# A change to a kernel

A Trainium2 kernel in raw Bass. Each change is traced through the code before it is run; then its result is given, and at the end why.

## The inputs

The reference program's inputs, by name, type and shape:

~~~text
x: float32 [2, 256, 256]
ctx_1024: float32 [2, 4096, 256]
mask_1x1xSxS2_bk1: bool [1, 1, 256, 4096]
L0_xattn_w_q: float32 [256, 256]
L0_xattn_b_q: float32 [256]
L0_xattn_w_k: float32 [256, 256]
L0_xattn_b_k: float32 [256]
L0_xattn_w_v: float32 [256, 256]
L0_xattn_b_v: float32 [256]
L0_xattn_w_o: float32 [256, 256]
L0_xattn_b_o: float32 [256]
L0_attn_Wq: float32 [256, 256]
L0_attn_Wk: float32 [256, 256]
L0_attn_Wv: float32 [512, 256]
L0_attn_Wg: float32 [512, 256]
L0_attn_Wo: float32 [256, 512]
L0_attn_gnorm_w: float32 [128]
L0_ffn_gate_w: float32 [256, 8]
L0_ffn_gate_b: float32 [8]
L0_ffn_expert_w: float32 [8, 256, 256]
L0_ffn_expert_b: float32 [8, 256]
~~~

## The kernel

This version passes the check below. Parts that the changes do not touch are left out, as marked.

~~~python
from contextlib import ExitStack, contextmanager
import numpy as np
import concourse.bass as bass
from concourse import mybir
F32 = mybir.dt.float32
BF16 = mybir.dt.bfloat16
I32 = mybir.dt.int32
U8 = mybir.dt.uint8
U16 = mybir.dt.uint16
ALU = mybir.AluOpType
ACT = mybir.ActivationFunctionType
AXX = mybir.AxisListType.X
AXXY = mybir.AxisListType.XY
P = 128
NB = 2
NQ = 256
D = 256
NKEY = 4096
NBLK = NKEY // P
NH, DK = 16, 16
QT = NQ // P
TT = NB * QT
KIN = D // P
KB = 7
CH = KB * P
HC = CH // 2
G = 4
NG = NH // G
STAGES = NB * NG
E1 = DK + 1
PADV = 32
VROW = NH * E1 + PADV - E1
NCH = 5
W0_OWN = NBLK - KB * (NCH - 1)
K_PART = (0, 1, 2, 0, 1, 0)
Q_PART = (0, 0, 0, 1, 1, 2)
NPROD = len(K_PART)
MROW = NPROD * DK
KROWS = MROW + 3
HF = P // DK
# ... lines 41 to 45 left out
NE = 8
# ... lines 47 to 49 left out
TILES = QT * G
NT = STAGES * TILES
# ... lines 52 to 58 stand in the diff
    for m in range(NT):
        st, i = divmod(m, TILES)
# ... lines 61 to 63 left out
TILE_STEP = tile_steps()
TILES_AT = {n: [m for m in range(NT) if TILE_STEP[m] == n] for n in range(-1, NU)}
# ... lines 66 to 75 stand in the diff
    XB_USES += [("rows", ROWS_AT[n_])] if n_ in ROWS_AT and ROWS_AT[n_] > 1 else []
# ... lines 77 to 90 stand in the diff
         ("y", 2), ("y", 3), ("w", 1), ("n3", 2), ("n3", 3), ("w", 2), ("w", 3)]
SIDES = [("ro", 0), ("ro", 1), ("logit", 0), ("logit", 1), ("bias", 0), ("ro", 2), ("ro", 3), ("bias", 1),
         ("logit", 2), ("logit", 3), ("bias", 2), ("bias", 3)]
TURN_AT = {what: n for n, what in enumerate(TURNS)}
SIDE_AT = {what: n for n, what in enumerate(SIDES)}
TB, SIDE = 0, 2
AT_BANKS = (0, 1, 5, 6)
# ... lines 98 to 101 left out
PAIR_BANKS = (5, 6, 1, 7)
RET_BANKS = (1, 7, 3, 4)
class Chunk:
    def __init__(self, sems, it, loop):
        self.sems, self.it, self.loop = sems, it, loop
    def __getitem__(self, name):
        return self.sems[name]
    def at(self, name, n):
        return self.sems[name], (self.it * PER[name] + n if self.loop else n)
def build(nc, a):
    with ExitStack() as ctx:
# ... lines 113 to 116 left out
        ident = sb("ident", [P, P])
        identb = sb("identb", [P, P], BF16)
        ones = sb("ones", [P, P])
        onesb = sb("onesb", [3, 512], BF16)
        x_in = sb("x_in", [P, TT, D])
        xbo = sb("xbo", [P, TT, D])
        xn = sb("xn", [P, TT, D])
        xnT = sb("xnT", [P, KIN, TT * P])
        wq = sb("wq", [P, KIN, D])
        wk = sb("wk", [P, KIN, D])
        wv = sb("wv", [P, KIN, D])
        wo = sb("wo", [P, KIN, D])
        bq = sb("bq", [P, KIN])
        bq4 = sb("bq4", [P, KIN])
        bk = sb("bk", [P, KIN])
        bv = sb("bv", [P, KIN])
        bo_row = sb("bo_row", [P, D])
# ... lines 134 to 140 left out
        index = sb("index", [1, NCH])
        code = sb("code", [1, 2, NCH])
        blocks = sb("blocks", [P, NBLK])
        flags = sb("flags", [P, 2, NBLK])
        wnd = sb("wnd", [1, 12, NCH])
        first_of = sb("first_of", [1, NCH])
        chunk_list = sb("chunk_list", [1, NCH], I32)
        n_more = sb("n_more", [1, 1], I32)
        only_first = sb("only_first", [1, 1], I32)
        pad_row = sb("pad_row", [1, NCH])
# ... lines 151 to 157 left out
        ctxT = sb("ctxT", [P, NB, KIN, CH])
# ... lines 159 to 162 left out
        kpart = sb("kpart", [P, KIN, 3, CH], BF16)
        kstack = sb("kstack", [P, NB, NH, CH], BF16)
        qstack = sb("qstack", [P, NH, NB, NQ], BF16)
        vals = sb("vals", [P, NB, KB, VROW])
# ... lines 167 to 178 left out
        stats = sb("stats", [P, TT, 6])
# ... lines 180 to 195 left out
        qpart = prob_room[:, 0:KIN * 3 * TT * P // 2].bitcast(BF16).rearrange("p (f c t) -> p f c t", f=KIN, c=3)
        q_rest = prob_room[:, KIN * 3 * TT * P // 2:KIN * 3 * TT * P // 2 + KIN * TT * P].rearrange("p (f t) -> p f t", f=KIN)
        ctx_loop = w_late[:, 0:NB * KIN * CH].rearrange("p (b f k) -> p b f k", b=NB, f=KIN)
# ... lines 199 to 215 left out
        at_tok = late2[:, 0:TT * D].rearrange("p (t c) -> p t c", t=TT)
        y_tok = late2[:, 1024:1024 + TT * NV].rearrange("p (t c) -> p t c", t=TT)
# ... lines 218 to 224 stand in the diff
            dve_post out_written settled windows_added""".split()
        s = {n: sem(n) for n in names}
        mask_loaded = [sem(f"mask_loaded{t}") for t in range(QT)]
        last = Chunk({n: sem(n) for n in PER}, 0, False)
        loop_sems = {n: sem(f"loop_{n}") for n in PER}
        block = ctx.enter_context(nc.Block())
        def settle(eng):
# ... lines 232 to 242 stand in the diff
        def _(sp):
# ... lines 244 to 256 stand in the diff
                sp.dma_start(mask_k[:, :, :], a["maskT"][bass.ds(first * P, CH), :].rearrange("(t p) q -> p t q", p=P)
# ... lines 258 to 312 stand in the diff
            loops_done(sp, more)
            settle(sp)
            load_masks(last, first)
            window(last, True)
            for t in range(TT):
                sp.wait_ge(s["pair_read"], NE * (t + 1))
                sp.dma_start(a["out"][t * P:(t + 1) * P, :], x_in[:, t, :]).then_inc(s["out_written"], 16)
            sp.wait_ge(s["out_written"], 16 * TT)
        @block.gpsimd
        def _(pool):
            constants = ((onesb[:, :], 1.0), (ones[:, :], 1.0), (acc[:, :, :, :], 0.0), (mrun[:, :, :], FLOOR_NEG), (vals[:, :, :, :], 1.0))
# ... lines 324 to 330 stand in the diff
                pool.tensor_copy(pad[:, :], which).then_inc(c["pad_taken"], 1)
                pool.wait_ge(*c.at("pad_taken", 1))
# ... lines 333 to 335 left out
                pool.wait_ge(*c.at("k_cut", 2))
                settle(pool)
                for kt in range(1, KB):
                    keys = slice(kt * P, (kt + 1) * P)
# ... lines 340 to 346 left out
            def window(c, late):
                for st in range(STAGES):
                    pool.wait_ge(*c.at("alpha_ready", st + 1))
                    settle(pool)
                    pool.tensor_tensor(acc[:, st, :, :], acc[:, st, :, :],
                                       alpha[:, st % 4, :].unsqueeze(2).to_broadcast([P, TILES, E1]), ALU.mult).then_inc(c["scaled"], 1)
                    if late and st == 2:
                        pool.wait_ge(s["w_loaded"], 16)
                        pool.wait_ge(s["x_loaded"], 16 * TT)
                        for t in range(TT):
                            pool.tensor_tensor(xbo[:, t, :], x_in[:, t, :], bo_row[:, :], ALU.add).then_inc(s["xbo_ready"], 1)
            with each_window(pool, more) as c:
                hide_rest(c, pads[:, bass.ds(c.it + 1, 1)])
                window(c, False)
                settle(pool)
            hide_rest(last, pads[:, 0:1])
# ... lines 363 to 388 stand in the diff
                if n >= 2:
                    if c.loop:
                        settle(pe)
                    pe.wait_ge(*release(c, *PAIRS[n - 2]))
                return A0 + 2 * (n % 2)
            def keys(c, n, tile):
                b, f = divmod(n, KIN)
# ... lines 396 to 442 stand in the diff
                    pe.wait_ge(*c.at("hide_first", 2))
                    if masked:
                        pe.wait_ge(*c.at("hide_rest", 1))
                pair = take_pair(c, "m", m)
                h = G * g + j
                for half_ in range(2):
                    out = bank[:, pair + half_, 0:HC]
                    hides = masked or half_ == 0
                    mm = pe.matmul(out, qstack[0:MROW, h, b, qt * P:(qt + 1) * P], kstack[0:MROW, b, h, half_ * HC:(half_ + 1) * HC],
                                   start=True, stop=not hides, skip_group_check=True)
                    if masked:
                        mm = pe.matmul(out, identb[:, :], hide_q[:, qt, half_ * HC:(half_ + 1) * HC], start=False, stop=True, skip_group_check=True)
                    elif half_ == 0:
                        pe.matmul(out[:, 0:P], identb[:, :], hide_q[:, qt, 0:P], start=False, stop=True, skip_group_check=True)
                mm.then_inc(c["max_ready"], 1)
            def take_last_bank(c, kind, st):
                n = XB_AT[kind, st]
                if n:
                    if c.loop:
                        settle(pe)
                    kind, st = XB_USES[n - 1]
                    pe.wait_ge(*c.at("mrows_ready" if kind == "rows" else "combined", st + 1))
            def turn_rows(c, st):
                pe.wait_ge(*c.at("max_cut", st + 1))
                take_last_bank(c, "rows", st)
                for qt in range(QT):
                    mm = pe.transpose(xbank_b[0:3 * G, qt * P:(qt + 1) * P],
                                      mpart[:, st % 2, qt, :, :].rearrange("p c h -> p (c h)"), identb[:, :])
                mm.then_inc(c["rows_turned"], 1)
            def turn_outputs(c, st):
                pe.wait_ge(*c.at("outT_ready", st + 1))
                take_last_bank(c, "out", st)
                for qt in range(QT):
                    mm = pe.transpose(bank[:, XB, qt * P:(qt + 1) * P], outT[:, st % 2, qt * P:(qt + 1) * P], ident[:, :])
                mm.then_inc(c["out_turned"], 1)
            def scores(c, u, jj, masked):
                st, kt = divmod(u, KB)
                b, g = divmod(st, NG)
                n = 2 * u + jj
# ... lines 482 to 488 stand in the diff
                    h = G * g + 2 * jj + hh
                    mm = pe.matmul(out[:, hh * NQ:(hh + 1) * NQ], kstack[0:KROWS, b, h, kt * P:(kt + 1) * P], qstack[0:KROWS, h, b, :],
                                   start=(hh == 0 or not hides), stop=not hides, skip_group_check=True)
                if hides:
                    mm = pe.matmul(out, identb[:, :], hide_k[:, kt, :].unsqueeze(1).to_broadcast([P, 2, NQ]),
                                   start=False, stop=True, skip_group_check=True)
                mm.then_inc(c["score_ready"], 1)
            def weighted(c, u):
# ... lines 497 to 501 left out
                for j in range(G):
                    e = (G * g + j) * E1
                    mm = pe.matmul(bank[32 * j:32 * j + PADV, OB, 0:NQ], vals[:, b, kt, e:e + PADV],
                                   prob[:, (2 * u + j // 2) % PROBS, (j % 2) * NQ:(j % 2 + 1) * NQ], start=(kt == 0), stop=(kt == KB - 1),
# ... lines 506 to 529 stand in the diff
                    st, kt = divmod(n, KB)
# ... lines 531 to 536 left out
                    if tiles:
                        max_tile(c, tiles.pop(0), masked)
# ... lines 539 to 545 stand in the diff
                    if n in ROWS_AT:
                        turn_rows(c, ROWS_AT[n])
                    if tail and n == AT_TURNED:
                        pe.wait_ge(*c.at("max_read", NT))
# ... lines 550 to 736 left out
            for pr in range(1, 4):
# ... lines 738 to 765 stand in the diff
                act.wait_ge(*c.at("k_ready", n + 1))
                if n >= 2:
                    if c.loop:
                        settle(act)
                    act.wait_ge(*c.at(f"k_stacked{n - 2}", 96))
# ... lines 771 to 794 stand in the diff
                    if c.loop:
                        settle(act)
                    act.wait_ge(*c.at(f"mrows_loaded{st % 2}", 16 * (st // 2)))
                act.copy(mrows[:, st % 2, :], xbank_b[0:3 * G, 0:NQ]).then_inc(c["mrows_ready"], 1)
                act.wait_ge(*c.at("diff_ready", st + 1))
# ... lines 800 to 804 left out
            def outputs_out(c, st):
                act.wait_ge(*c.at("prob_used", KB * (st + 1)))
# ... lines 807 to 810 left out
                act.copy(outT[:, st % 2, :], bank[:, OB, 0:NQ]).then_inc(c["outT_ready"], 1)
            def exps(c, n):
                u, jj = divmod(n, 2)
                act.wait_ge(*c.at("score_ready", n + 1))
                if jj == 0 and u >= 3:
                    if c.loop:
# ... lines 817 to 823 stand in the diff
                assert TURNS[len(takes)] == (kind, t)
                act.wait_ge(s["turned"], len(takes) + 1)
                act.activation(out, src, ACT.Identity if "bias" in how else ACT.Copy, **how).then_inc(s["turn_taken"], 1)
# ... lines 827 to 829 left out
            def take_at(t):
                act.wait_ge(s["turned"], TURN_AT["at", t] + 1)
                act.activation(xnT[:, 0, t * P:(t + 1) * P], bank[:, turn_bank("at", t), 0:P], ACT.Identity, bias=bv[:, 0:1]).then_inc(s["at_half"], 1)
# ... lines 833 to 847 stand in the diff
                    if n and n % KB == 0:
# ... lines 849 to 854 stand in the diff
                        take_at(1)
# ... lines 856 to 860 left out
            def take_v(t):
                act.wait_ge(s["proj_ready"], 3 * t + 2)
                act.copy(v_tok[:, t, :], bank[:, 3, :]).then_inc(s["v_taken"], 1)
# ... lines 864 to 921 left out
        def _(dve):
# ... lines 923 to 928 left out
            def pre(ins, wait=True):
                then("dve_pre", ins, wait)
# ... lines 931 to 942 left out
            def normalize(which, src, tiles, done, between=()):
                t0, m = tiles[0], len(tiles)
                for t in tiles:
                    then(which, dve.bn_aggr(moments[:, t, :], stats[:, t, :]), t == tiles[-1])
                then(which, dve.tensor_scalar(nw[:, 0, 0:m], moments[:, t0:t0 + m, 1], EPS, None, ALU.add))
                rsqrt(which, nw[:, 0, 0:m], nw[:, 1, 0:m], nw[:, 2, 0:m], nw[:, 3, 0:m], between)
                for t in tiles:
                    dve.tensor_scalar(xn[:, t, :], src[:, t, :], moments[:, t, 0:1], nw[:, 3, t - t0:t - t0 + 1],
                                      ALU.subtract, ALU.mult).then_inc(s[done], 1)
            def layernorms(which, src, tiles, done, between=()):
                for t in tiles:
                    then(which, dve.bn_stats(stats[:, t, :], src[:, t, :]), t == tiles[-1])
                normalize(which, src, tiles, done, between)
# ... lines 956 to 961 stand in the diff
            starts = code[:, 1, :]
# ... lines 963 to 968 left out
            pre(dve.tensor_tensor(sums3.rearrange("p (c k) -> p c k", c=NBLK), quads[:, :, 0, :], quads[:, :, 1, :], ALU.add))
# ... lines 970 to 978 stand in the diff
                return row[:, 0:W0_OWN], row[:, W0_OWN:].rearrange("p (w k) -> p w k", k=KB)
            low, rest = windows_of(0)
            pre(dve.tensor_reduce(wnd[:, 0, 0:1], low, AXX, ALU.max), False)
            pre(dve.tensor_reduce(wnd[:, 0, 1:NCH], rest, AXX, ALU.max))
# ... lines 983 to 1006 stand in the diff
                def link(ins, wait=True):
                    done[0] += 1
                    ins.then_inc(c["dve_chain"], 1)
                    if wait:
                        dve.wait_ge(*c.at("dve_chain", done[0]))
                def keys_cut(n):
                    f = n % KIN
                    pair = A0 + 2 * (PAIR_AT["k", n] % 2)
                    rest = k_rest[:, n % 2, :]
                    dve.wait_ge(*c.at("k_hi", n + 1))
# ... lines 1017 to 1032 stand in the diff
                    dve.wait_ge(*c.at("max_ready", m + 1))
                    dve.tensor_reduce(cneg[:, st % 2, i:i + 1], bank[:, pair:pair + 2, 0:HC], AXXY, ALU.max, negate=True).then_inc(c["max_read"], 1)
                    if i == TILES - 1:
                        dve.wait_ge(*c.at("max_read", m + 1))
                        new_maximum(st)
                def new_maximum(st):
# ... lines 1039 to 1045 left out
                    dve.tensor_tensor(mdiff[:, st % 2, :], mnew[:, :], mrun[:, st, :], ALU.subtract).then_inc(c["diff_ready"], 1)
# ... lines 1047 to 1051 left out
                    link(dve.tensor_tensor(mrest[:, :, :], mv, mp[:, :, 0, :], ALU.subtract), wait=False)
                    link(dve.tensor_tensor(mp[:, :, 1, :], mv, mp[:, :, 0, :], ALU.subtract))
                    dve.tensor_tensor(mp[:, :, 2, :], mrest[:, :, :], mp[:, :, 1, :], ALU.subtract).then_inc(c["max_cut"], 1)
                    dve.wait_ge(*c.at("diff_ready", st + 1))
                    link(dve.tensor_copy(mrun[:, st, :], mnew[:, :]))
                def combine(st):
                    dve.wait_ge(*c.at("scaled", st + 1))
                    if c.loop:
                        settle(dve)
                    dve.wait_ge(*c.at("out_turned", st + 1))
# ... lines 1062 to 1081 stand in the diff
                    if n in OUT_AT:
                        combine(OUT_AT[n])
# ... lines 1084 to 1269 left out
~~~

## The check

Each version is built for the chip and then run in the instruction-level simulator with its race detector on. The run must end, and the outputs must be finite and agree with the reference within bounds. A version can fail by a data race, a semaphore race, a deadlock, NaN or inf, wrong values, a read of memory that it has not written, or a refusal by the build. The simulator fills memory that was never written with NaN and refuses most reads of bytes that still belong to an earlier tile.

## Change 1, to the kernel above

~~~diff
--- before.py
+++ after.py
@@ -52,7 +52,7 @@
 NU = STAGES * KB
 NVP = 4
 PROBS = 6
-WARM_UP = 24
+WARM_UP, WARM_AGAIN, WARM_LAST = 12, 6, 12
 FIRST_TILES = 12
 def tile_steps():
     out = []
@@ -66,10 +66,12 @@
 LAST_TILE = [TILE_STEP[st * TILES + TILES - 1] for st in range(STAGES)]
 ROWS_AT = {LAST_TILE[st] + 3: st for st in range(1, STAGES)}
 OUT_AT = {KB * (st + 1) + 1: st for st in range(STAGES - 1)}
-FIRST = [("k", 0), ("q", 0), ("k", 1)] + [("m", m) for m in range(8)] + [("k", 2), ("m", 8), ("m", 9), ("k", 3)]
-PAIRS = FIRST + [("m", m) for m in range(10, NT)]
+LATER = {4: ("k", 3), 14: ("v", 0), 18: ("v", 1)}
+PAIRS = [("k", 0), ("k", 1)] + [("m", m) for m in range(8)] + [("k", 2)] + [("m", m) for m in range(8, FIRST_TILES)]
+for n_ in range(NU):
+    PAIRS += [("m", m) for m in TILES_AT[n_]] + ([LATER[n_]] if n_ in LATER else [])
 PAIR_AT = {what: n for n, what in enumerate(PAIRS)}
-A0, S0, OB, XB = 0, 4, 6, 7
+A0, QB, S0, OB, XB = 0, 2, 4, 6, 7
 XB_USES = [("rows", 0), ("rows", 1)]
 for n_ in range(NU):
     XB_USES += [("out", OUT_AT[n_])] if n_ in OUT_AT else []
@@ -77,14 +79,14 @@
 XB_USES += [("out", STAGES - 1)]
 XB_AT = {what: n for n, what in enumerate(XB_USES)}
 AT_TURNED = 46
-DVE_CHAIN = 6 + 5 * STAGES
-PER = {"k_ready": 4, "k_hi": 4, "k_taken": 4, "k_cut": 4, "xnT_ready": 1, "xnT_evac": 2, "q_ready": KIN, "q_hi": KIN,
-       "q_taken": KIN, "q_cut": KIN, "v_ready": 8, "v_evac": 8, "max_ready": NT, "max_read": NT, "diff_ready": STAGES,
+DVE_CHAIN = 5 * STAGES
+PER = {"k_ready": 4, "k_hi": 4, "k_taken": 4, "k_mid": 4, "k_cut": 4, "v_ready": NVP + 2, "v_evac": NVP + 2,
+       "max_ready": NT, "max_read": NT, "diff_ready": STAGES,
        "max_cut": STAGES, "alpha_ready": STAGES, "rows_turned": STAGES, "mrows_ready": STAGES, "score_ready": 2 * NU,
        "prob_ready": 2 * NU, "prob_used": NU, "outT_ready": STAGES, "out_turned": STAGES, "scaled": STAGES,
        "combined": STAGES, "hide_first": 2, "hide_rest": 1, "pad_taken": 1, "masks_loaded": 32, "ctx_loaded0": 16, "ctx_loaded1": 16,
        "mrows_loaded0": 8 * STAGES, "mrows_loaded1": 8 * STAGES,
-       "k_stacked0": 96, "k_stacked1": 96, "k_stacked2": 96, "k_stacked3": 96, "q_stacked0": 96, "q_stacked1": 96,
+       "k_stacked0": 96, "k_stacked1": 96, "k_stacked2": 96, "k_stacked3": 96,
        "dve_chain": DVE_CHAIN}
 TURNS = [("at", 0), ("at", 1), ("n2", 0), ("n2", 1), ("at", 2), ("at", 3), ("qk", 0), ("n2", 2), ("qk", 1),
          ("n2", 3), ("qk", 2), ("qk", 3), ("y", 0), ("y", 1), ("n3", 0), ("n3", 1), ("w", 0),
@@ -218,7 +220,7 @@
         bank = ctx.enter_context(nc.psum_tensor("bank", [P, 8, 512], F32))
         xbank_b = bank[:, XB, :].bitcast(BF16)
         names = """x_loaded index_loaded wk_loaded wq_loaded wv_loaded w_loaded wo_loaded late_loaded const_ready ident_ready ones_loaded
-            wq_ready dve_pre xn_ready seen_ready seen_summed list_ready clear_ready pad_ready pad_spread pad_copied
+            bias_loaded wq_ready xnT_ready xnT_evac q_ready q_hi q_taken q_mid q_cut q_stacked0 q_stacked1 rest_ready dve_pre xn_ready seen_ready seen_summed list_ready clear_ready pad_ready pad_spread pad_copied
             xbo_ready at_ready at_half o_ready x1_taken n2_ready n3_ready turned turn_taken
             proj_ready v_taken tanh_ready rope_read rope_ready gated_ready att_ready att_done ret_ready
             sq_ready y_ready side_ready side_taken neg_max exp_ready w_ready pair_ready pair_read
@@ -232,11 +234,10 @@
             eng.sem_inc(s["settled"], 1)
         @contextmanager
         def each_window(eng, count):
-            with eng.Fori(0, 2) as twos:
-                with eng.If(twos * 2 < count):
-                    with eng.Fori(0, 2) as ones_:
-                        with eng.If(twos * 2 + ones_ < count):
-                            yield Chunk(loop_sems, twos * 2 + ones_, True)
+            with eng.If(count > 0):
+                with eng.Fori(0, NCH - 1) as it:
+                    with eng.If(it < count):
+                        yield Chunk(loop_sems, it, True)
         def loops_done(eng, count):
             eng.wait_ge(s["windows_added"], count + 1)
         @block.sync
@@ -244,13 +245,16 @@
             for t in range(QT):
                 sp.dma_start(mask_all[:, t, :], a["mask"][t * P:(t + 1) * P, :]).then_inc(mask_loaded[t], 16)
             sp.dma_start(index[:, :], a["index"]).then_inc(s["index_loaded"], 16)
+            sp.dma_start(bq[:, :], a["bq"]).then_inc(s["bias_loaded"], 16)
+            sp.dma_start(bk[:, :], a["bk"]).then_inc(s["bias_loaded"], 16)
+            sp.dma_start(wk[:, :, :], a["wk"].rearrange("(c p) n -> p c n", p=P)).then_inc(s["wk_loaded"], 16)
             sp.wait_ge(s["const_ready"], 1)
             sp.dma_start(kstack[MROW:KROWS, :, :, :].rearrange("r b h k -> r (b h k)").rearrange("r (n k) -> r n k", k=512),
                          onesb[:, :].unsqueeze(1).to_broadcast([3, NB * NH * CH // 512, 512])).then_inc(s["ones_loaded"], 16)
-            def load_ctx(c, first, tile):
-                for b in range(NB):
-                    sp.dma_start(tile[:, b, :, :], a["ctxT"][b, :, bass.ds(first * P, CH)].rearrange("(f p) k -> p f k", p=P)
-                                 ).then_inc(c[f"ctx_loaded{b}"], 16)
+            sp.dma_start(wv[:, :, :], a["wv"].rearrange("(c p) n -> p c n", p=P)).then_inc(s["wv_loaded"], 16)
+            def load_ctx(c, b, first, tile):
+                sp.dma_start(tile[:, b, :, :], a["ctxT"][b, :, bass.ds(first * P, CH)].rearrange("(f p) k -> p f k", p=P)
+                             ).then_inc(c[f"ctx_loaded{b}"], 16)
             def load_masks(c, first):
                 sp.dma_start(mask_q[:, :, :], a["mask"][:, bass.ds(first * P, CH)].rearrange("(t p) k -> p t k", p=P)
                              ).then_inc(c["masks_loaded"], 16)
@@ -258,55 +262,67 @@
                              ).then_inc(c["masks_loaded"], 16)
             def stack_keys(c, n):
                 b, f = divmod(n, KIN)
-                sp.wait_ge(*c.at("k_cut", n + 1))
-                for i, part in enumerate(K_PART):
-                    sp.dma_start(kstack[DK * i:DK * (i + 1), b, f * HF:(f + 1) * HF, :], kpart[:, f, part, :]).then_inc(c[f"k_stacked{n}"], 16)
-            def stack_queries(c, f):
-                sp.wait_ge(*c.at("q_cut", f + 1))
-                for i, part in enumerate(Q_PART):
-                    sp.dma_start(qstack[DK * i:DK * (i + 1), f * HF:(f + 1) * HF, :, :].rearrange("r h b q -> r h (b q)"),
-                                 qpart[:, f, part, :]).then_inc(c[f"q_stacked{f}"], 16)
+                for part, ready in enumerate(("k_hi", "k_mid", "k_cut")):
+                    sp.wait_ge(*c.at(ready, n + 1))
+                    for i in range(NPROD):
+                        if K_PART[i] == part:
+                            sp.dma_start(kstack[i:MROW:NPROD, b, f * HF:(f + 1) * HF, :], kpart[:, f, part, :]).then_inc(c[f"k_stacked{n}"], 16)
+            def stack_queries(f):
+                for part, ready in enumerate(("q_hi", "q_mid", "q_cut")):
+                    sp.wait_ge(s[ready], f + 1)
+                    for i in range(NPROD):
+                        if Q_PART[i] == part:
+                            sp.dma_start(qstack[i:MROW:NPROD, f * HF:(f + 1) * HF, :, :].rearrange("r h b q -> r h (b q)"),
+                                         qpart[:, f, part, :]).then_inc(s[f"q_stacked{f}"], 16)
             def load_rows(c, st):
                 b, g = divmod(st, NG)
                 sp.wait_ge(*c.at("mrows_ready", st + 1))
                 sp.dma_start(qstack[MROW:KROWS, G * g:G * g + G, b, :], mrows[:, st % 2, :]).then_inc(c[f"mrows_loaded{st % 2}"], 16)
             def window(c, late):
                 stack_keys(c, 0)
-                stack_queries(c, 0)
                 stack_keys(c, 1)
-                stack_queries(c, 1)
                 if late:
                     sp.dma_start(w_ret[:, :, :], a["w_ret"].rearrange("(c p) n -> p c n", p=P)).then_inc(s["late_loaded"], 16)
                     sp.dma_start(w_reto[:, :, :], a["w_reto"].rearrange("(c p) n -> p c n", p=P)).then_inc(s["late_loaded"], 16)
                 load_rows(c, 0)
                 stack_keys(c, 2)
+                load_rows(c, 1)
                 stack_keys(c, 3)
-                load_rows(c, 1)
+                load_rows(c, 2)
                 if late:
+                    sp.dma_start(wo[:, :, :], a["wo"].rearrange("(c p) n -> p c n", p=P)).then_inc(s["wo_loaded"], 16)
+                    sp.dma_start(bv[:, :], a["bv"]).then_inc(s["wo_loaded"], 16)
                     sp.dma_start(w_gate[:, :, :], a["w_gate"].rearrange("(c p) n -> p c n", p=P)).then_inc(s["late_loaded"], 16)
                     sp.dma_start(b_exp[:, :], a["b_exp"]).then_inc(s["late_loaded"], 16)
                     sp.dma_start(rope[:, :, :, :], a["rope"]).then_inc(s["late_loaded"], 16)
                     sp.dma_start(decay[:, :, :], a["decay"]).then_inc(s["late_loaded"], 16)
                     sp.dma_start(gn[:, :], a["gn"].rearrange("(p a) -> p a", a=1)).then_inc(s["late_loaded"], 16)
                     sp.dma_start(gb_row[:, :], a["gb"].rearrange("(a n) -> a n", a=1).to_broadcast([P, NE])).then_inc(s["late_loaded"], 16)
+                load_rows(c, 3)
+                load_rows(c, 4)
+                if late:
                     sp.wait_ge(*c.at("k_taken", 4))
-                    sp.wait_ge(*c.at("v_evac", 8))
+                    sp.wait_ge(*c.at("v_evac", NVP + 2))
                     sp.dma_start(w_exp[0], a["w_exp"][:, 0:P, :].rearrange("e p n -> p e n")).then_inc(s["late_loaded"], 16)
                     sp.wait_ge(*c.at("k_stacked2", 96))
                     sp.wait_ge(*c.at("k_stacked3", 96))
                     sp.dma_start(w_exp[1], a["w_exp"][:, P:2 * P, :].rearrange("e p n -> p e n")).then_inc(s["late_loaded"], 16)
-                for st in range(2, STAGES):
+                for st in range(5, STAGES):
                     load_rows(c, st)
             sp.wait_ge(s["list_ready"], 1)
             first = sp.value_load(chunk_list[0:1, 0:1], min_val=0, max_val=NBLK - KB)
-            load_ctx(last, first, ctxT)
-            sp.wait_ge(s["list_ready"], 3)
+            load_ctx(last, 0, first, ctxT)
+            stack_queries(0)
+            load_ctx(last, 1, first, ctxT)
+            stack_queries(1)
+            sp.wait_ge(s["rest_ready"], 1)
             more = sp.value_load(n_more[0:1, 0:1], min_val=0, max_val=NCH - 1)
             with each_window(sp, more) as c:
                 loops_done(sp, c.it)
                 settle(sp)
                 nxt = sp.value_load(chunk_list[0:1, bass.ds(c.it + 1, 1)], min_val=0, max_val=NBLK - KB)
-                load_ctx(c, nxt, ctx_loop)
+                for b in range(NB):
+                    load_ctx(c, b, nxt, ctx_loop)
                 load_masks(c, nxt)
                 window(c, False)
                 settle(sp)
@@ -324,7 +340,7 @@
             for where, value in constants:
                 pool.memset(where, value).then_inc(s["const_ready"], 1)
             pool.wait_ge(s["const_ready"], 5)
-            pool.wait_ge(s["list_ready"], 3)
+            pool.wait_ge(s["list_ready"], 2)
             more = pool.value_load(n_more[0:1, 0:1], min_val=0, max_val=NCH - 1)
             pool.wait_ge(s["pad_copied"], 1)
             def hide_rest(c, which):
@@ -363,26 +379,40 @@
             window(last, True)
         @block.tensor
         def _(pe):
+            def warm_up(count):
+                for _ in range(count):
+                    pe.matmul(bank[:, OB, 0:P], ones[:, :], ones[:, :], start=True, stop=True)
             pe.wait_ge(s["const_ready"], 2)
-            pe.wait_ge(s["ident_ready"], 16 + 1)
-            for _ in range(WARM_UP):
-                pe.matmul(bank[:, OB, 0:P], ident[:, :], ident[:, :], start=True, stop=True)
+            warm_up(WARM_UP)
+            pe.wait_ge(s["ident_ready"], 16)
+            for t in range(TT):
+                pe.wait_ge(s["xn_ready"], t + 1)
+                for f in range(KIN):
+                    mm = pe.transpose(bank[:, S0 + f, t * P:(t + 1) * P], xn[:, t, f * P:(f + 1) * P], ident[:, :])
+            mm.then_inc(s["xnT_ready"], 1)
+            warm_up(WARM_AGAIN)
+            pe.wait_ge(s["wq_ready"], 2)
+            pe.wait_ge(s["xnT_evac"], KIN)
+            def queries(f):
+                for i in range(KIN):
+                    mm = pe.matmul(bank[:, QB + f, :], wq[:, i, f * P:(f + 1) * P], xnT[:, i, :], start=(i == 0), stop=(i == KIN - 1))
+                mm.then_inc(s["q_ready"], 1)
+            queries(0)
             pe.wait_ge(s["seen_ready"], 2)
             pe.matmul(bank[0:1, XB, 0:2 * NBLK], ones[:, 0:1], flags[:, :, :].rearrange("p a b -> p (a b)"),
                       start=True, stop=True).then_inc(s["seen_summed"], 1)
-            for _ in range(WARM_UP):
-                pe.matmul(bank[:, OB, 0:P], ident[:, :], ident[:, :], start=True, stop=True)
-            pe.wait_ge(s["list_ready"], 3)
+            queries(1)
+            pe.wait_ge(s["list_ready"], 2)
             more = pe.value_load(n_more[0:1, 0:1], min_val=0, max_val=NCH - 1)
+            pe.wait_ge(s["pad_ready"], 1)
+            pe.matmul(bank[:, OB, 0:NCH], ones[0:1, :], pad_row[:, :], start=True, stop=True).then_inc(s["pad_spread"], 1)
             pe.wait_ge(s["clear_ready"], 1)
             clear = pe.value_load(only_first[0:1, 0:1], min_val=0, max_val=1)
-            pe.wait_ge(s["pad_ready"], 1)
-            pe.matmul(bank[:, OB, 0:NCH], ones[0:1, :], pad_row[:, :], start=True, stop=True).then_inc(s["pad_spread"], 1)
             def release(c, kind, n):
                 if kind == "k":
                     return c.at("k_taken", n + 1)
-                if kind == "q":
-                    return c.at("q_taken", KIN)
+                if kind == "v":
+                    return c.at("v_evac", NVP + n + 1)
                 return c.at("max_read", n + 1)
             def take_pair(c, kind, n):
                 n = PAIR_AT[kind, n]
@@ -396,47 +426,36 @@
                 pe.wait_ge(s["wk_loaded"], 32)
                 pe.wait_ge(*c.at(f"ctx_loaded{b}", 16))
                 pair = take_pair(c, "k", n)
+                if n == 1:
+                    pe.wait_ge(s["q_taken"], KIN)
                 for h in range(2):
                     for i in range(KIN):
                         mm = pe.matmul(bank[:, pair + h, 0:HC], wk[:, i, f * P:(f + 1) * P], tile[:, b, i, h * HC:(h + 1) * HC],
                                        start=(i == 0), stop=(i == KIN - 1))
                 mm.then_inc(c["k_ready"], 1)
-            def queries(c):
-                for t in range(TT):
-                    pe.wait_ge(s["xn_ready"], t + 1)
-                    for f in range(KIN):
-                        mm = pe.transpose(bank[:, S0 + f, t * P:(t + 1) * P], xn[:, t, f * P:(f + 1) * P], ident[:, :])
-                mm.then_inc(c["xnT_ready"], 1)
-                pe.wait_ge(s["wq_ready"], 1)
-                pair = take_pair(c, "q", 0)
-                pe.wait_ge(*c.at("xnT_evac", KIN))
-                for f in range(KIN):
+            def value_blocks(c, b, blocks, out, tile):
+                for k in blocks:
                     for i in range(KIN):
-                        mm = pe.matmul(bank[:, pair + f, :], wq[:, i, f * P:(f + 1) * P], xnT[:, i, :], start=(i == 0), stop=(i == KIN - 1))
-                    mm.then_inc(c["q_ready"], 1)
+                        mm = pe.matmul(out[:, (k - blocks[0]) * D:(k - blocks[0] + 1) * D], tile[:, b, i, k * P:(k + 1) * P], wv[:, i, :],
+                                       start=(i == 0), stop=(i == KIN - 1))
+                mm.then_inc(c["v_ready"], 1)
             def values(c, n, tile):
-                b, k2 = divmod(n, NVP)
-                pe.wait_ge(*c.at(f"ctx_loaded{b}", 16))
                 if n == 0:
                     pe.wait_ge(s["wv_loaded"], 16)
+                    pe.wait_ge(s["xnT_evac"], KIN)
                 if n >= 2:
-                    if c.loop:
-                        settle(pe)
                     pe.wait_ge(*c.at("v_evac", n - 1))
-                for k in range(2 * k2, min(2 * k2 + 2, KB)):
-                    for i in range(KIN):
-                        mm = pe.matmul(bank[:, S0 + n % 2, (k % 2) * D:(k % 2 + 1) * D], tile[:, b, i, k * P:(k + 1) * P], wv[:, i, :],
-                                       start=(i == 0), stop=(i == KIN - 1))
-                mm.then_inc(c["v_ready"], 1)
+                value_blocks(c, 0, range(2 * n, min(2 * n + 2, KB)), bank[:, S0 + n % 2, :], tile)
+            def later_values(c, n, tile):
+                pair = take_pair(c, "v", n)
+                value_blocks(c, 1, range(4 * n, min(4 * n + 4, KB)), bank[:, pair:pair + 2, :].rearrange("p b k -> p (b k)"), tile)
             def max_tile(c, m, masked):
                 st, i = divmod(m, TILES)
                 b, g = divmod(st, NG)
                 qt, j = divmod(i, G)
                 if i == 0:
+                    pe.wait_ge(s[f"q_stacked{g // 2}"], 96)
                     pe.wait_ge(*c.at(f"k_stacked{2 * b + g // 2}", 96))
-                    if c.loop:
-                        settle(pe)
-                    pe.wait_ge(*c.at(f"q_stacked{g // 2}", 96))
                     if c.loop:
                         settle(pe)
                 if m == 0:
@@ -482,7 +501,7 @@
                 if n >= 2:
                     pe.wait_ge(*c.at("prob_ready", n - 1))
                 else:
-                    pe.wait_ge(*c.at("v_evac", 2 * NVP))
+                    pe.wait_ge(*c.at("v_evac", NVP))
                 out = bank[:, S0 + jj, :]
                 hides = masked or kt == 0
                 for hh in range(2):
@@ -506,24 +525,20 @@
                                    tile_position=(0, 32 * j), skip_group_check=True)
                 mm.then_inc(c["prob_used"], 1)
             def window(c, tile, masked, tail):
+                if tail:
+                    warm_up(WARM_LAST)
                 keys(c, 0, tile)
-                queries(c)
                 keys(c, 1, tile)
                 values(c, 0, tile)
                 values(c, 1, tile)
-                for n in range(4):
-                    max_tile(c, 2 * n, masked)
-                    max_tile(c, 2 * n + 1, masked)
-                    values(c, 2 + n, tile)
-                values(c, 6, tile)
+                values(c, 2, tile)
+                values(c, 3, tile)
+                for m in range(8):
+                    max_tile(c, m, masked)
+                keys(c, 2, tile)
                 turn_rows(c, 0)
-                keys(c, 2, tile)
-                max_tile(c, 8, masked)
-                max_tile(c, 9, masked)
-                values(c, 7, tile)
-                keys(c, 3, tile)
-                max_tile(c, 10, masked)
-                max_tile(c, 11, masked)
+                for m in range(8, FIRST_TILES):
+                    max_tile(c, m, masked)
                 pe.wait_ge(s["pad_copied"], 1)
                 pe.wait_ge(s["ones_loaded"], 16)
                 for n in range(NU):
@@ -539,7 +554,12 @@
                     scores(c, n, 1, masked)
                     for m in tiles:
                         max_tile(c, m, masked)
+                    if n in LATER:
+                        kind, i = LATER[n]
+                        (keys if kind == "k" else later_values)(c, i, tile)
                     if n:
+                        if n == NU // NB + 1:
+                            pe.wait_ge(*c.at("v_evac", NVP + 2))
                         weighted(c, n - 1)
                     if n in OUT_AT:
                         turn_outputs(c, OUT_AT[n])
@@ -738,28 +758,27 @@
                 pair(3, pr)
         @block.scalar
         def _(act):
-            for t in range(TT):
-                act.dma_start(x_in[:, t, :], a["x"][t * P:(t + 1) * P, :]).then_inc(s["x_loaded"], 16)
+            act.dma_start(x_in[:, :, :], a["x"].rearrange("(t p) c -> p t c", p=P)).then_inc(s["x_loaded"], 16)
             act.dma_start(ident[:, :], a["ident"]).then_inc(s["ident_ready"], 16)
-            act.dma_start(bk[:, :], a["bk"]).then_inc(s["wk_loaded"], 16)
-            act.dma_start(wk[:, :, :], a["wk"].rearrange("(c p) n -> p c n", p=P)).then_inc(s["wk_loaded"], 16)
-            act.dma_start(bq[:, :], a["bq"]).then_inc(s["wq_loaded"], 16)
             act.dma_start(wq[:, :, :], a["wq"].rearrange("(c p) n -> p c n", p=P)).then_inc(s["wq_loaded"], 16)
-            act.dma_start(wv[:, :, :], a["wv"].rearrange("(c p) n -> p c n", p=P)).then_inc(s["wv_loaded"], 16)
+            act.dma_start(bo_row[:, :], a["bo"].rearrange("(a n) -> a n", a=1).to_broadcast([P, D])).then_inc(s["w_loaded"], 16)
             act.wait_ge(s["ident_ready"], 16)
             act.copy(identb[:, :], ident[:, :]).then_inc(s["ident_ready"], 1)
-            act.dma_start(bo_row[:, :], a["bo"].rearrange("(a n) -> a n", a=1).to_broadcast([P, D])).then_inc(s["w_loaded"], 16)
-            act.dma_start(wo[:, :, :], a["wo"].rearrange("(c p) n -> p c n", p=P)).then_inc(s["wo_loaded"], 16)
-            act.dma_start(bv[:, :], a["bv"]).then_inc(s["wo_loaded"], 16)
-            act.wait_ge(s["wq_loaded"], 32)
+            act.wait_ge(s["bias_loaded"], 32)
+            act.wait_ge(s["wq_loaded"], 16)
             act.mul(bq4[:, :], bq[:, :], DK ** -0.5).then_inc(s["wq_ready"], 1)
             act.mul(wq[:, :, :], wq[:, :, :], DK ** -0.5).then_inc(s["wq_ready"], 1)
             act.wait_ge(s["wq_ready"], 2)
+            act.wait_ge(s["xnT_ready"], 1)
+            for f in range(KIN):
+                act.copy(xnT[:, f, :], bank[:, S0 + f, :]).then_inc(s["xnT_evac"], 1)
+            for f in range(KIN):
+                act.wait_ge(s["q_ready"], f + 1)
+                act.activation(qpart[:, f, 0, :], bank[:, QB + f, :], ACT.Identity, bias=bq4[:, f:f + 1]).then_inc(s["q_hi"], 1)
             act.wait_ge(s["pad_spread"], 1)
             act.copy(pads[:, :], bank[:, OB, 0:NCH]).then_inc(s["pad_copied"], 1)
-            act.wait_ge(s["list_ready"], 3)
+            act.wait_ge(s["list_ready"], 2)
             more = act.value_load(n_more[0:1, 0:1], min_val=0, max_val=NCH - 1)
-            act.wait_ge(s["wk_loaded"], 32)
             act.wait_ge(s["const_ready"], 5)
             def keys_high(c, n):
                 f = n % KIN
@@ -771,24 +790,20 @@
                 pair = A0 + 2 * (PAIR_AT["k", n] % 2)
                 act.activation(kpart[:, f, 0, :].rearrange("p (h k) -> p h k", h=2), bank[:, pair:pair + 2, 0:HC], ACT.Identity,
                                bias=bk[:, f:f + 1]).then_inc(c["k_hi"], 1)
-            def queries_high(c):
-                act.wait_ge(*c.at("xnT_ready", 1))
-                for f in range(KIN):
-                    act.copy(xnT[:, f, :], bank[:, S0 + f, :]).then_inc(c["xnT_evac"], 1)
-                pair = A0 + 2 * (PAIR_AT["q", 0] % 2)
-                for f in range(KIN):
-                    act.wait_ge(*c.at("q_ready", f + 1))
-                    act.activation(qpart[:, f, 0, :], bank[:, pair + f, :], ACT.Identity, bias=bq4[:, f:f + 1]).then_inc(c["q_hi"], 1)
             def hide_first(c):
                 act.wait_ge(*c.at("masks_loaded", 32))
                 act.activation(hide_q[:, :, 0:P], mask_q[:, :, 0:P], ACT.Copy, scale=HIDDEN).then_inc(c["hide_first"], 1)
                 act.activation(hide_k[:, 0, :], mask_k[:, 0, :], ACT.Copy, scale=HIDDEN).then_inc(c["hide_first"], 1)
             def values_out(c, n):
-                b, k2 = divmod(n, NVP)
-                nk = min(2, KB - 2 * k2)
                 act.wait_ge(*c.at("v_ready", n + 1))
-                act.copy(vals[:, b, 2 * k2:2 * k2 + nk, 0:NH * E1].rearrange("p k (h e) -> p k h e", e=E1)[:, :, :, 0:DK],
-                         bank[:, S0 + n % 2, 0:nk * D].rearrange("p (k h d) -> p k h d", k=nk, h=NH)).then_inc(c["v_evac"], 1)
+                if n < NVP:
+                    b, blocks, src = 0, range(2 * n, min(2 * n + 2, KB)), bank[:, S0 + n % 2, :]
+                else:
+                    pair = A0 + 2 * (PAIR_AT["v", n - NVP] % 2)
+                    b, blocks, src = 1, range(4 * (n - NVP), min(4 * (n - NVP) + 4, KB)), bank[:, pair:pair + 2, :].rearrange("p b k -> p (b k)")
+                nk = len(blocks)
+                act.copy(vals[:, b, blocks[0]:blocks[0] + nk, 0:NH * E1].rearrange("p k (h e) -> p k h e", e=E1)[:, :, :, 0:DK],
+                         src[:, 0:nk * D].rearrange("p (k h d) -> p k h d", k=nk, h=NH)).then_inc(c["v_evac"], 1)
             def rows_out(c, st):
                 act.wait_ge(*c.at("rows_turned", st + 1))
                 if st >= 2:
@@ -817,7 +832,8 @@
                         settle(act)
                     act.wait_ge(*c.at("prob_used", u - 2))
                 if n == 0:
-                    act.wait_ge(*c.at("q_stacked1", 96))
+                    act.wait_ge(s["q_stacked0"], 96)
+                    act.wait_ge(s["q_stacked1"], 96)
                 act.activation(prob[:, n % PROBS, :], bank[:, S0 + jj, :], ACT.Exp).then_inc(c["prob_ready"], 1)
             takes = []
             def take_turn(kind, t, out, src, **how):
@@ -833,15 +849,12 @@
                 take_turn("at", t, xnT[:, 1, t * P:(t + 1) * P], bank[:, turn_bank("at", t), P:2 * P], bias=bv[:, 1:2])
             def window(c, tail):
                 keys_high(c, 0)
-                queries_high(c)
                 keys_high(c, 1)
                 hide_first(c)
-                for n in range(7):
+                for n in range(NVP):
                     values_out(c, n)
+                keys_high(c, 2)
                 rows_out(c, 0)
-                keys_high(c, 2)
-                values_out(c, 7)
-                keys_high(c, 3)
                 for n in range(NU):
                     exps(c, 2 * n)
                     exps(c, 2 * n + 1)
@@ -849,6 +862,9 @@
                         outputs_out(c, n // KB - 1)
                     if n in ROWS_AT:
                         rows_out(c, ROWS_AT[n])
+                    if n - 1 in LATER:
+                        kind, i = LATER[n - 1]
+                        (keys_high if kind == "k" else values_out)(c, i if kind == "k" else NVP + i)
                     if tail and n == AT_TURNED + 1:
                         act.wait_ge(s["wo_loaded"], 32)
                         take_at(0)
@@ -956,6 +972,8 @@
                 dve.wait_ge(s[done], tiles[-1] + 1)
             dve.sem_inc(s["windows_added"], 1)
             pre(dve.memset(wnd[:, :, :], 1.0), False)
+            dve.wait_ge(s["x_loaded"], 16)
+            layernorms("dve_pre", x_in, range(TT), "xn_ready")
             dve.wait_ge(s["index_loaded"], 16)
             pre(dve.tensor_scalar(code[:, 0, :], index[:, :], float(KB), float(W0_OWN + 1 - KB), ALU.mult, ALU.add))
             pre(dve.tensor_scalar(code[:, 1, :], code[:, 0, :], 1.0, None, ALU.max))
@@ -970,9 +988,6 @@
             pre(dve.tensor_reduce(blocks[:, :], sums3.rearrange("p (c k) -> p c k", c=NBLK), AXX, ALU.add))
             dve.tensor_scalar(flags[:, 0, :], blocks[:, :], ALL_HIDDEN - 0.5, None, ALU.is_lt).then_inc(s["seen_ready"], 1)
             dve.tensor_scalar(flags[:, 1, :], blocks[:, :], 0.5, None, ALU.is_gt).then_inc(s["seen_ready"], 1)
-            dve.wait_ge(s["x_loaded"], 16 * TT)
-            for t in range(TT):
-                pre(dve.bn_stats(stats[:, t, :], x_in[:, t, :]), t == TT - 1)
             dve.wait_ge(s["seen_summed"], 1)
             def windows_of(kind):
                 row = bank[0:1, XB, kind * NBLK:(kind + 1) * NBLK]
@@ -983,24 +998,32 @@
             pre(dve.scalar_tensor_tensor(wnd[:, 1, :], wnd[:, 0, :], 0.5, starts, ALU.is_gt, ALU.mult))
             pre(dve.tensor_reduce(first_of[:, 0:1], wnd[:, 1, :], AXX, ALU.max))
             dve.tensor_scalar(chunk_list[:, 0:1], first_of[:, 0:1], 1.0, 0.0, ALU.subtract, ALU.max).then_inc(s["list_ready"], 1)
-            for r in range(1, NCH):
-                pre(dve.scalar_tensor_tensor(wnd[:, 1 + r, :], wnd[:, r, :], first_of[:, r - 1:r], wnd[:, r, :], ALU.is_lt, ALU.mult))
-                pre(dve.tensor_reduce(first_of[:, r:r + 1], wnd[:, 1 + r, :], AXX, ALU.max))
-            dve.tensor_scalar(chunk_list[:, 1:NCH], first_of[:, 1:NCH], 1.0, 0.0, ALU.subtract, ALU.max).then_inc(s["list_ready"], 1)
-            pre(dve.tensor_scalar(wnd[:, 7, 0:NCH - 1], first_of[:, 1:NCH], 0.5, None, ALU.is_gt))
-            pre(dve.tensor_reduce(wnd[:, 11, 0:1], wnd[:, 7, 0:NCH - 1], AXX, ALU.add))
-            dve.tensor_copy(n_more[:, :], wnd[:, 11, 0:1]).then_inc(s["list_ready"], 1)
-            normalize("dve_pre", x_in, range(TT), "xn_ready")
+            pre(dve.tensor_scalar(wnd[:, 7, :], wnd[:, 0, :], 0.5, None, ALU.is_gt))
+            pre(dve.tensor_reduce(wnd[:, 11, 0:1], wnd[:, 7, :], AXX, ALU.add))
+            pre(dve.tensor_scalar(wnd[:, 11, 1:2], wnd[:, 11, 0:1], 1.0, 0.0, ALU.subtract, ALU.max))
+            dve.tensor_copy(n_more[:, :], wnd[:, 11, 1:2]).then_inc(s["list_ready"], 1)
+            dve.scalar_tensor_tensor(pad_row[:, :], index[:, :], wnd[:, 11, 1:2], wnd[:, 7, 0:1].to_broadcast([1, NCH]),
+                                     ALU.is_equal, ALU.mult).then_inc(s["pad_ready"], 1)
             low, rest = windows_of(1)
             pre(dve.tensor_reduce(wnd[:, 8, 1:NCH], rest[:, :, 1:KB], AXX, ALU.max))
             pre(dve.scalar_tensor_tensor(wnd[:, 9, :], starts, first_of[:, 0:1], wnd[:, 8, :], ALU.is_equal, ALU.mult))
             pre(dve.tensor_reduce(wnd[:, 10, 0:1], wnd[:, 9, :], AXX, ALU.max))
             dve.tensor_scalar(only_first[:, :], wnd[:, 10, 0:1], 0.5, None, ALU.is_lt).then_inc(s["clear_ready"], 1)
-            dve.tensor_scalar(pad_row[:, :], first_of[:, :], 1.0, None, ALU.is_equal).then_inc(s["pad_ready"], 1)
-            dve.wait_ge(s["list_ready"], 3)
+            dve.wait_ge(s["wq_ready"], 1)
+            for f in range(KIN):
+                dve.wait_ge(s["q_hi"], f + 1)
+                dve.scalar_tensor_tensor(q_rest[:, f, :], bank[:, QB + f, :], bq4[:, f:f + 1], qpart[:, f, 0, :],
+                                         ALU.add, ALU.subtract).then_inc(s["q_taken"], 1)
+                dve.wait_ge(s["q_taken"], f + 1)
+                dve.tensor_copy(qpart[:, f, 1, :], q_rest[:, f, :]).then_inc(s["q_mid"], 1)
+                dve.wait_ge(s["q_mid"], f + 1)
+                dve.tensor_tensor(qpart[:, f, 2, :], q_rest[:, f, :], qpart[:, f, 1, :], ALU.subtract).then_inc(s["q_cut"], 1)
+            for r in range(1, NCH):
+                pre(dve.scalar_tensor_tensor(wnd[:, 1 + r, :], wnd[:, r, :], first_of[:, r - 1:r], wnd[:, r, :], ALU.is_lt, ALU.mult))
+                pre(dve.tensor_reduce(first_of[:, r:r + 1], wnd[:, 1 + r, :], AXX, ALU.max))
+            dve.tensor_scalar(chunk_list[:, 1:NCH], first_of[:, 1:NCH], 1.0, 0.0, ALU.subtract, ALU.max).then_inc(s["rest_ready"], 1)
+            dve.wait_ge(s["list_ready"], 2)
             more = dve.value_load(n_more[0:1, 0:1], min_val=0, max_val=NCH - 1)
-            dve.wait_ge(s["wk_loaded"], 32)
-            dve.wait_ge(s["wq_ready"], 2)
             dve.wait_ge(s["const_ready"], 5)
             def window(c, tail):
                 done = [0]
@@ -1017,16 +1040,9 @@
                     dve.scalar_tensor_tensor(rest.rearrange("p (h k) -> p h k", h=2), bank[:, pair:pair + 2, 0:HC], bk[:, f:f + 1],
                                              kpart[:, f, 0, :].rearrange("p (h k) -> p h k", h=2), ALU.add, ALU.subtract).then_inc(c["k_taken"], 1)
                     dve.wait_ge(*c.at("k_taken", n + 1))
-                    link(dve.tensor_copy(kpart[:, f, 1, :], rest))
+                    dve.tensor_copy(kpart[:, f, 1, :], rest).then_inc(c["k_mid"], 1)
+                    dve.wait_ge(*c.at("k_mid", n + 1))
                     dve.tensor_tensor(kpart[:, f, 2, :], rest, kpart[:, f, 1, :], ALU.subtract).then_inc(c["k_cut"], 1)
-                def queries_cut(f):
-                    pair = A0 + 2 * (PAIR_AT["q", 0] % 2)
-                    dve.wait_ge(*c.at("q_hi", f + 1))
-                    dve.scalar_tensor_tensor(q_rest[:, f, :], bank[:, pair + f, :], bq4[:, f:f + 1], qpart[:, f, 0, :],
-                                             ALU.add, ALU.subtract).then_inc(c["q_taken"], 1)
-                    dve.wait_ge(*c.at("q_taken", f + 1))
-                    link(dve.tensor_copy(qpart[:, f, 1, :], q_rest[:, f, :]))
-                    dve.tensor_tensor(qpart[:, f, 2, :], q_rest[:, f, :], qpart[:, f, 1, :], ALU.subtract).then_inc(c["q_cut"], 1)
                 def take_maximum(m):
                     st, i = divmod(m, TILES)
                     pair = A0 + 2 * (PAIR_AT["m", m] % 2)
@@ -1062,20 +1078,17 @@
                     dve.tensor_tensor(acc[:, st, :, :], acc[:, st, :, :],
                                       bank[:, XB, 0:NQ].rearrange("p (i e) -> p i e", e=PADV)[:, :, 0:E1], ALU.add).then_inc(c["combined"], 1)
                 keys_cut(0)
-                queries_cut(0)
-                queries_cut(1)
                 keys_cut(1)
                 for m in range(8):
                     take_maximum(m)
                 keys_cut(2)
-                take_maximum(8)
-                take_maximum(9)
-                keys_cut(3)
-                take_maximum(10)
-                take_maximum(11)
+                for m in range(8, FIRST_TILES):
+                    take_maximum(m)
                 for n in range(NU):
                     for m in TILES_AT[n]:
                         take_maximum(m)
+                    if n in LATER and LATER[n][0] == "k":
+                        keys_cut(LATER[n][1])
                     if tail and n == AT_TURNED - 3:
                         dve.wait_ge(*c.at("combined", NG))
                         attention_tokens(0)
~~~

### Trace

1. Diff in order.
- Constants: warm-up split 12/6/12. `PAIRS` is rebuilt with `LATER = {4: k3, 14: v0, 18: v1}`. `QB=2` names banks 2 and 3.
- `PER` loses the q and xnT names, gains `k_mid`, and sets `v_ready`/`v_evac` to 6. `DVE_CHAIN` becomes 20 or more by stage count.
- Names: the q and xnT semaphores become global, and `bias_loaded` and `rest_ready` are new.
- `each_window`: one `Fori` of 4 under an `If`.
- SP: bq, bk, wk and wv loads move here. `kstack`/`qstack` rows are interleaved `i:MROW:NPROD`. Late loads move, and wo and bv are placed late.
- Pool: `list_ready` wait goes 3 to 2.
- PE: transposes and queries come before the window, `WARM_LAST` is added under tail, and values are split.
- ACT: x arrives by one DMA, and the queries are evacuated early.
- DVE: layernorm comes first, `n_more`/`pad_row` are computed differently, queries are cut once, and the chunk list comes later.

2. Pair order. PE issues k0, k1, m0..m7, k2, m8..m11, then per step the tiles and then LATER. `PAIRS` lists the same. k0 is index 0 (banks 0,1), k1 index 1 (banks 2,3), m0 index 2 (banks 0,1, after `k_taken` 1), k2 index 10, m8 index 11. ACT and DVE take the same parity from `PAIR_AT`. Closed.

3. Do the queries in banks 2 and 3 collide with k1? `keys(c, 1, …)` adds `pe.wait_ge(s["q_taken"], KIN)`. `q_taken` is incremented by the DVE read of `bank[:, QB + f, :]`, itself after `q_hi`. Both readers are finished. Closed for the first window and for later ones.

4. S0 reuse. Transposes fill banks 4 and 5, ACT copies them out with `xnT_evac`, and `values(c, 0, …)` waits for 2. `values(2)` waits `v_evac` 1 and `values(3)` waits 2. The first scores wait `v_evac` 4, so both banks are free. Closed.

5. Stacking. Destination rows are i, i+6, …, i+90. For i=5 the last is 95, so rows 96 to 98 of the ones are untouched. The partition step sits in dim 0, which the Trainium skill's DMA page requires. Q and K use the same interleave, so products pair correctly. DMA counts: K_PART has two 0s, two 1s, one 2 and one more 0, six in all, giving 96. Q_PART also gives 96. `exps(0)` waits both `q_stacked` at 96 before prob overwrites `qpart`. Closed.

6. LATER at step 4. PE issues k3, and ACT takes it in its step 5 after exps 10 and 11. Those need `score_ready` 12. In PE step 5 the first tile needs only the pair before k3. The next tile, which needs `k_taken` 4, comes in step 6, after scores(5,1). Then ACT can reach `k_hi` 4. No cycle appears. v0 (n=14) and v1 (n=18) are evacuated by ACT at steps 15 and 19. The batch-1 wait `v_evac` 6 lies at `NU // NB + 1` = 29. Closed.

7. Window list. Index 0..4 gives starts 1, 5, 12, 19, 26. Window 0 is the last in descending order, so its place is `more`; `index == more` times the flag of window 0 equals the old `first_of == 1`. With none seen, the count is 0, `more` is 0 and the flag is 0, as before. `chunk_list[1:]` is read by SP only after `rest_ready`. Closed.

8. identb. PE now waits only `ident_ready` 16. The `identb` copy comes before the ACT muls whose `wq_ready` 2 PE waits for, and the Trainium skill's TensorE page calls ScalarE's queue strict FIFO. `ident` itself is covered by the 16. Closed.

9. Bank OB. The spread matmul writes `bank[:, OB, 0:NCH]` and ACT reads it into `pads`, then increments `pad_copied`. `warm_up(WARM_LAST)` now writes `bank[:, OB, 0:P]` at the head of the tail window, while the printed `pe.wait_ge(s["pad_copied"], 1)` stands later in that window. `clear_ready` comes from DVE and does not depend on ACT's copy. With `more` > 0 an earlier loop window passes the `pad_copied` wait first. With `more` = 0 only the left-out call lines could order the two. This is a possible race, dependent on input and on unseen lines.

10. x load. Before, TT = 4 DMAs each gave 16, totalling 64. After: `act.dma_start(x_in[:, :, :], …).then_inc(s["x_loaded"], 16)`, totalling 16. The DVE wait was lowered to `dve.wait_ge(s["x_loaded"], 16)`. Who else waits? In Pool's `window`, under `if late and st == 2`, stands `pool.wait_ge(s["x_loaded"], 16 * TT)`, which is 64. The Pool hunk covers only its `list_ready` wait, so this line is unchanged. Does anything else raise `x_loaded`? The only printed producer is the one DMA, and the old total was exactly 64 from the removed loop. The semaphore stays at 16.

11. Consequence. `window(last, True)` always runs on Pool. At st = 2 it has scaled stages 0 to 2, then stops for ever. `scaled` remains 3. DVE `combine(3)` waits `scaled` 4, `combined` never reaches 4, PE's next use of bank XB waits on that, and the xbo rows are never produced. The outputs are not written, so SP never gets past its wait on `out_written`. This holds for every input and schedule.

12. Weighing. The hang through `x_loaded` (16 supplied, 64 awaited) is certain. The OB warm-up against ACT's pads read is earlier in time but conditional on zero extra windows and on unseen call lines. The forecast is a deadlock, with the race as the alternative.

Verdict before the run: it deadlocks (chance of passing: 3 in 100).

### Result

The version failed with a data race.

~~~text
PsumBankConflict: PSUM bank conflict (core 0): PE WRITE(bank) and the earlier Activation READ(bank) both use PSUM bank 6, partitions 0-31, and nothing orders them: the earlier instruction is Activation instruction #12 and engine PE is only synchronized with Activation instructions through #9.
Prior Instruction I-4945 : ACT TensorCopy wait:S[pad_spread]>=1 out=[dt.float32@pads_set:[[5, 128], [1, 5]]] in=[dt.float32@bank_set+3072:[[4096, 128], [1, 5]]]  update:S[pad_copied]++1
Current Instruction I-3518 :  PE Matmult out=[dt.float32@bank_set+3072:[[4096, 128], [1, 128]]] in=[dt.float32@ones_set:[[128, 128], [1, 128]], dt.float32@ones_set:[[128, 128], [1, 128]]] start_tensor_calc=True stop_tensor_calc=True tile_size=(128, 128) tile_position=(0, 0) 
~~~

## Trying a fix

Step 9 found it: Activation's read of `bank[:, OB, 0:NCH]`, with `pad_copied`, against PE's `warm_up(WARM_LAST)` in bank 6. Two stale counts are also mended: `x_loaded` from step 10, and `wk_loaded`, which `keys` awaits at 32 though the moved `wk` load supplies 16.

~~~diff
--- before.py
+++ after.py
@@ -369,5 +369,5 @@
                     if late and st == 2:
                         pool.wait_ge(s["w_loaded"], 16)
-                        pool.wait_ge(s["x_loaded"], 16 * TT)
+                        pool.wait_ge(s["x_loaded"], 16)
                         for t in range(TT):
                             pool.tensor_tensor(xbo[:, t, :], x_in[:, t, :], bo_row[:, :], ALU.add).then_inc(s["xbo_ready"], 1)
@@ -424,5 +424,5 @@
             def keys(c, n, tile):
                 b, f = divmod(n, KIN)
-                pe.wait_ge(s["wk_loaded"], 32)
+                pe.wait_ge(s["wk_loaded"], 16)
                 pe.wait_ge(*c.at(f"ctx_loaded{b}", 16))
                 pair = take_pair(c, "k", n)
@@ -527,4 +527,5 @@
             def window(c, tile, masked, tail):
                 if tail:
+                    pe.wait_ge(s["pad_copied"], 1)
                     warm_up(WARM_LAST)
                 keys(c, 0, tile)
~~~

PE now waits for the `pads` copy before rewriting bank 6. That copy needs only `q_ready` and `pad_spread`, both issued earlier by PE, so no cycle arises. The counts of 16 match the single loads of `x_in` and `wk`, and `bk` is covered by `bias_loaded`. The main risk is another hidden fault, in the loop waits that lost `settle` or in unprinted waits; a pass is more likely than not. Chance of passing: 66 in 100.

The patched version passed the check.

The run confirms the patched version under the simulator's race detector; it was not run on a chip. The wait cures the fault, but the `WARM_LAST` matmuls can no longer overlap the copy; it could also stand before `clear` is loaded (not run). The two lowered counts were not tested alone. "That copy needs only `q_ready` and `pad_spread`" is false: ACT also waits earlier for `ident_ready`, `bias_loaded`, `wq_loaded`, `wq_ready` and `xnT_ready`. None of these depends on the `WARM_LAST` matmuls, so there is still no cycle.

## Why change 1 failed

The deciding rule, which the Trainium skill's PSUM page states, is that two engines on one bank and quadrant must be ordered. Before the change no warm-up followed the spread, and the next printed writer of OB, `weighted`, came after the `pad_copied` wait. That page reports PSUM_COLLISION and wrong data for overlapping accesses, so a chip is exposed. If the write lands first, `pads` takes sums of 128 ones (not run).

The trace in hindsight. Step 9 found the exact pair, then set it aside as "a possible race, dependent on input and on unseen lines". Step 12 ranked it below a hang that stands much later. `warm_up(WARM_LAST)` is the first statement of the tail window, while the `x_loaded` wait of 64 is reached only at `st == 2`. With zero extra windows, PE meets the unordered write first.

The `x_loaded` shortfall of step 10 is sound as a second fault (not run alone). The patched version waits for 16, so it does not have it.

No step visited `pe.wait_ge(s["wk_loaded"], 32)` in `keys`. PE would hang there at the first key projection, before step 11's point, so step 11's picture of Pool stopping at `st == 2` with `scaled` at 3 is false for this version: no key projection means no `alpha_ready`, and Pool never gets that far. Step 12's claim that the hang through `x_loaded` "is certain" is false for the same reason. It also undoes step 9's remark that an earlier loop window passes the `pad_copied` wait: that window would stop in `keys` first. The race being reported suggests that no loop window ran, which is likely but not printed.

To carry over. When dummy matmuls are added or moved, check that they are ordered, directly or through another engine, against every other engine's reads and writes of the PSUM bank and quadrants that they write. When loads are merged or change semaphore, recount every wait on it, and rank the faults by where each engine meets them.
